# A change to a kernel

A Trainium2 kernel in raw Bass. Each change is traced through the code before it is run; then its result is given, and at the end why.

## The inputs

From the reference program:

~~~python
kernel_name = 'mk_recurrent_d2_jaxref_r8_718d5f'
~~~

The reference program's inputs, by name, type and shape:

~~~text
L0_attn_hidden_states: float32 [1, 1024, 256]
L0_attn_Wq: float32 [256, 2048]
L0_attn_bq: float32 [2048]
L0_attn_Wc: float32 [256, 1]
L0_attn_bc: float32 [1]
L0_attn_Wk: float32 [256, 128]
L0_attn_bk: float32 [128]
L0_attn_Wv: float32 [256, 128]
L0_attn_bv: float32 [128]
L0_attn_Wlk: float32 [256, 2048]
L0_attn_blk: float32 [2048]
L0_attn_Wlv: float32 [256, 2048]
L0_attn_blv: float32 [2048]
L0_attn_qn_w: float32 [128]
L0_attn_kn_w: float32 [128]
L0_attn_sink_k: float32 [16, 128]
L0_attn_sink_v: float32 [16, 128]
L0_attn_Wo: float32 [2048, 256]
L0_attn_bo: float32 [256]
L0_ffn_router_w: float32 [32, 256]
L0_ffn_gate_w: float32 [32, 96, 256]
L0_ffn_up_w: float32 [32, 96, 256]
L0_ffn_down_w: float32 [32, 256, 96]
L1_attn_Wq: float32 [2048, 256]
L1_attn_bq: float32 [2048]
L1_attn_Wk: float32 [512, 256]
L1_attn_bk: float32 [512]
L1_attn_Wv: float32 [512, 256]
L1_attn_bv: float32 [512]
L1_attn_Wo: float32 [256, 2048]
L1_attn_bo: float32 [256]
L1_attn_key_weights: float32 [32]
L1_ffn_weight: float32 [256, 256]
L1_ffn_lora_A: float32 [8, 16, 256]
L1_ffn_lora_B: float32 [8, 256, 16]
L1_ffn_router_w: float32 [8, 256]
~~~

## The kernel

This version passes the check below. Parts that the changes do not touch are left out, as marked.

~~~python
import numpy as np
import concourse.bass as bass
from concourse import mybir
from contextlib import ExitStack
F32 = mybir.dt.float32
BF16 = mybir.dt.bfloat16
FR = mybir.dt.float32r
I32 = mybir.dt.int32
U16 = mybir.dt.uint16
ALU = mybir.AluOpType
ACT = mybir.ActivationFunctionType
AX = mybir.AxisListType.X
P = 128
S = 1024
T = S // P
D = 256
KT = D // P
QKV = 384
H0, HD0, ROPE0, RB = 16, 128, 64, 16
C0 = S // RB
# ... lines 21 to 23 left out
E0, I0, TOP0 = 32, 96, 4
CH = 3
# ... lines 26 to 29 left out
E1, R1, TOP1 = 8, 16, 2
SCALING1 = 2.0
MAGIC = float(0x5F3759DF)
def ge(eng, sem, value):
    if not isinstance(value, int) or value > 0:
        eng.wait_ge(sem, value)
class Link:
    def __init__(self, eng, sem, base=0):
        self.eng, self.sem, self.count, self.base = eng, sem, 0, base
# ... lines 39 to 57 left out
def build(nc, din, dout):
    with ExitStack() as ctx:
        def allocator(stack):
            return lambda name, shape, dt=F32: stack.enter_context(nc.sbuf_tensor(name, shape, dt))
        sb = allocator(ctx)
# ... lines 63 to 69 stand in the diff
        WT = TMP[0:E0].rearrange("e a n -> e (a n)")
        ID = sb("ID", [P, P])
        IDB = sb("IDB", [P, P], BF16)
        MASK1 = sb("MASK1", [P, P], BF16)
        BOB = sb("BOB", [P, D])
        ST6 = sb("ST6", [P, T, 6])
        MV = sb("MV", [P, T, 2])
        SC = sb("SC", [P, 4, T])
        RWT = sb("RWT", [P, KT, E0 + E1])
        T8 = sb("T8", [P, T, 8])
        SM = sb("SM", [P, 3, T])
        SEL1 = sb("SEL1", [E1, P])
        layer0 = ctx.enter_context(ExitStack())
# ... lines 83 to 89 stand in the diff
        CW = sb0("CW", [P, KT, 2 * HD0 + 1])
        ENT = sb0("ENT", [P, KT, C0])
        CK = sb0("CK", [P, 2, C0 + 1])
# ... lines 93 to 102 stand in the diff
        S0T = TAB[:, :, 256:384]
        consts = sem("consts")
        loads = {}
# ... lines 106 to 112 stand in the diff
            turned = sem(f"{tag}_turned")
            copied = sem(f"{tag}_copied")
            with nc.Block() as block:
                if with_loads:
                    @block.sync
                    def _(sp):
                        sp.dma_start(X[:], din["x"].rearrange("(t p) d -> p t d", p=P)).then_inc(x_loaded, 16)
                        sp.dma_start(ID[:], din["ident"]).then_inc(x_loaded, 16)
                        load(sp, IDB[:].bitcast(U16), din["ident_b"])
                        load(sp, MASKS[:].bitcast(U16), din["mask0"])
                        load(sp, MASK1[:].bitcast(U16), din["mask1"])
                        load(sp, RWT[:], din["router_t"].rearrange("(k p) e -> p k e", p=P))
                        load(sp, CW[:], din["cw"].rearrange("(k p) e -> p k e", p=P))
                        load(sp, SKT[:], din["sink_k_t"])
                        load(sp, BOB[:], din["bo0"].partition_broadcast(P))
# ... lines 128 to 131 left out
                else:
                    @block.sync
                    def _(sp):
# ... lines 135 to 141 left out
                        sp.dma_start(C1T, din["cos1"].rearrange("(t p) d -> p t d", p=P)).then_inc(t1_loaded, 16)
                        sp.dma_start(S1T, din["sin1"].rearrange("(t p) d -> p t d", p=P)).then_inc(t1_loaded, 16)
                        sp.wait_ge(consts, 16 * loads["n"])
                @block.vector
                def _(dve):
# ... lines 147 to 157 left out
                    for t in range(T):
                        nc.vector.tensor_scalar(XN[:, t, :], X[:, t, :], MV[:, t, 0:1], SC[:, 1, t:t + 1],
                                                ALU.subtract, ALU.mult).then_inc(xn_ready, 1)
                @block.tensor
                def _(pe):
                    for t in range(T):
                        pe.wait_ge(xn_ready, t + 1)
                        ge(pe, copied, t - 3)
                        for k in range(KT):
                            ins = nc.tensor.transpose(PS[:, t % 4, k * P:(k + 1) * P],
                                                      XN[:, t, k * P:(k + 1) * P], ID[:])
                        ins.then_inc(turned, 1)
                @block.scalar
                def _(act):
                    for t in range(T):
                        act.wait_ge(turned, t + 1)
# ... lines 174 to 180 stand in the diff
            expd = sem(f"{tag}_exp")
            w_ready = sem(f"{tag}_w_ready")
# ... lines 183 to 185 left out
            n = T * E
            def buf(i):
                return LG[:, i, 0:n].rearrange("p (t e) -> p t e", e=E)
            def each(col):
                return col.unsqueeze(2).to_broadcast([P, T, E])
            if compress:
# ... lines 192 to 203 left out
                x_upper = sem("x_upper")
                act_order = sem("c_act_order")
            with nc.Block() as block:
                @block.tensor
                def _(pe):
# ... lines 209 to 220 left out
                    if compress:
# ... lines 222 to 227 left out
                        for k in range(KT):
                            ins = nc.tensor.matmul(PS[0:C0, 5, 0:2 * HD0], ENT[:, k, :], CW[:, k, 0:2 * HD0],
                                                   start=(k == 0), stop=(k == KT - 1))
                        ins.then_inc(c_kv, 1)
                        pe.wait_ge(c_key, 1)
                        nc.tensor.transpose(PS[:, 6, 0:C0], CKE[0:C0, 0:HD0], ID[0:C0, 0:C0]).then_inc(c_turn, 1)
                    pe.wait_ge(w_ready, 1)
                    for t in range(T):
                        ins = nc.tensor.transpose(PS[0:E, 1 + t // 4, (t % 4) * P:(t % 4 + 1) * P],
                                                  buf(5)[:, t, :], ID[:])
                    ins.then_inc(w_turned, 1)
                if compress:
# ... lines 240 to 254 stand in the diff
                @block.sync
                def _(sp):
                    if compress:
                        sp.dma_start(BCS[0:1, 0:1], din["bc"]).then_inc(bc_loaded, 16)
                        sp.dma_start(CKB[0:C0, :], din["cb"].partition_broadcast(C0)).then_inc(c_load, 16)
                        sp.dma_start(CKN[0:C0, :], din["kn"].partition_broadcast(C0)).then_inc(c_load, 16)
                        sp.dma_start(CCO[0:C0, :], din["cos_e"]).then_inc(c_load, 16)
                        sp.dma_start(CSI[0:C0, :], din["sin_e"]).then_inc(c_load, 16)
# ... lines 263 to 270 left out
                def _(dve):
                    v = nc.vector
                    if compress:
# ... lines 274 to 282 left out
                        v.tensor_tensor(row, row, small.unsqueeze(2).to_broadcast([1, C0, RB]),
                                        ALU.subtract).then_inc(c_max, 1)
# ... lines 285 to 295 left out
                    v.tensor_tensor(buf(6), buf(0), each(T8[:, :, 0]), ALU.subtract).then_inc(shifted, 1)
# ... lines 297 to 348 left out
        WG = BIG[:, o:o + 2 * KT * QKV].rearrange("p (s k n) -> p s k n", s=2, k=KT); o += 2 * KT * QKV
        WU = BIG[:, o:o + 2 * KT * QKV].rearrange("p (s k n) -> p s k n", s=2, k=KT); o += 2 * KT * QKV
        WD = BIG[:, o:o + 2 * CH * D].rearrange("p (s c n) -> p s c n", s=2, c=CH); o += 2 * CH * D
# ... lines 352 to 354 left out
        UN = 2 * CH
        w_loaded = [sem("moe_loaded_even"), sem("moe_loaded_odd")]
        pieces = []
        for c in range(CH):
# ... lines 359 to 364 left out
        def load_experts(sp, g, p):
            sp.dma_start(WG[:, p], din["gate_t"][:, bass.ds(g * QKV, QKV)]
                         .rearrange("(k p) n -> p k n", p=P)).then_inc(w_loaded[p], 16)
            sp.dma_start(WU[:, p], din["up_t"][:, bass.ds(g * QKV, QKV)]
# ... lines 369 to 374 stand in the diff
        CKB = BIG[:, o:o + 2 * HD0]; o += 2 * HD0
        CKN = BIG[:, o:o + HD0]; o += HD0
# ... lines 377 to 403 stand in the diff
        wn = BIG[:, o:o + 2 * HD0].rearrange("p (a d) -> p a d", a=2)
        with nc.Block() as block:
            @block.sync
            def _(sp):
                def step(g, p):
                    if not isinstance(g, int):
                        sp.wait_ge(w_split, g - 1)
                        load_experts(sp, g, p)
                        sp.wait_ge(h_ready, UN * (g - 1))
                    for c, a, b, e in pieces:
                        sp.dma_start(WX[a:b, p, c, :],
                                     wt_dram[bass.ds(g * EG + e, 1), :].to_broadcast([b - a, S])
                                     ).then_inc(wx_loaded[p], 16)
                step(0, 0)
                step(1, 1)
                sp.dma_start(tcos, din["cos0"].rearrange("(t p) d -> p t d", p=P)).then_inc(tab_loaded, 16)
                sp.dma_start(tsin, din["sin0"].rearrange("(t p) d -> p t d", p=P)).then_inc(tab_loaded, 16)
                sp.dma_start(wn[:, 0, :], din["qn"].partition_broadcast(P)).then_inc(tab_loaded, 16)
                sp.dma_start(wn[:, 1, :], din["kn"].partition_broadcast(P)).then_inc(tab_loaded, 16)
                with sp.Fori(2, GROUPS0 - 1, 2) as g:
# ... lines 424 to 430 stand in the diff
                    pe.wait_ge(h_split, v + 1)
                    for j in range(4):
                        t = 4 * n + j
                        for x, (h, w) in enumerate(((HUH, WDH), (HUH, WDL), (HUL, WDH))):
# ... lines 435 to 439 left out
                def step(g, p):
                    pe.wait_ge(w_split, g + 1)
                    for q in range(UN):
                        c, n = q // 2, q % 2
                        v = g * UN + q
                        for bank, (wh, wl), used, done in ((4, (WGH, WGL), g_used, g_done),
                                                           (5, (WUH, WUL), h_ready, u_done)):
                            ge(pe, used, v - 1)
                            for k in range(KT):
                                for x, (w, a) in enumerate(((wh, XH), (wh, XL), (wl, XH))):
                                    ins = nc.tensor.matmul(PS[:, bank + 2 * n, :], w[:, p, k, c * P:(c + 1) * P],
                                                           a[:, k, n * 512:(n + 1) * 512],
                                                           start=(k == 0 and x == 0), stop=(k == KT - 1 and x == 2))
                            ins.then_inc(done, 1)
                        if q >= 2:
                            down(v - 2, p, (q - 2) // 2, n, isinstance(g, int) and g == 0 and q < 4)
                        elif not (isinstance(g, int) and g == 0):
                            down(v - 2, 1 - p, CH - 1, n, False)
                step(0, 0)
                step(1, 1)
                with pe.Fori(2, GROUPS0 - 1, 2) as g:
                    step(g, 0)
                    step(g + 1, 1)
                down(GROUPS0 * UN - 2, 1, CH - 1, 0, False)
                down(GROUPS0 * UN - 1, 1, CH - 1, 1, False)
            @block.scalar
            def _(act):
# ... lines 467 to 476 stand in the diff
                    nc.scalar.activation(HUH[:, n, :], HU[:, n, :], ACT.Copy).then_inc(h_upper, 1)
                def step(g, p, last=False):
                    for q in range(UN):
                        v = g * UN + q
                        act.wait_ge(g_done, v + 1)
                        ge(act, h_ready, v - 1)
                        nc.scalar.activation(SG[:, q % 2, :], PS[:, 4 + 2 * (q % 2), :], ACT.Silu).then_inc(g_used, 1)
                        if q or not isinstance(g, int) or g:
# ... lines 485 to 491 stand in the diff
                    step(g, 0)
                    step(g + 1, 1)
# ... lines 494 to 501 left out
            def _(dve):
                def lower_units(v, n):
                    dve.wait_ge(h_upper, v + 1)
                    nc.vector.tensor_tensor(HUL[:, n, :], HU[:, n, :], HUH[:, n, :].bitcast(F32),
                                            ALU.subtract).then_inc(h_split, 1)
                def step(g, p):
                    dve.wait_ge(wx_loaded[p], (g - p) * (8 * len(pieces)) + 16 * len(pieces))
                    for q in range(UN):
                        v = g * UN + q
                        c, n = q // 2, q % 2
                        dve.wait_ge(g_used, v + 1)
                        nc.vector.tensor_tensor(SG[:, q % 2, :], SG[:, q % 2, :],
                                                WX[:, p, c, n * 512:(n + 1) * 512], ALU.mult).then_inc(hu_link, 1)
                        dve.wait_ge(hu_link, v + 1)
                        dve.wait_ge(u_done, v + 1)
                        ge(dve, h_split, v - 1)
                        nc.vector.tensor_tensor(HU[:, q % 2, :], SG[:, q % 2, :], PS[:, 5 + 2 * (q % 2), :],
                                                ALU.mult).then_inc(h_ready, 1)
                        if q or not isinstance(g, int) or g:
                            lower_units(v - 1, 1 - n)
                step(0, 0)
                step(1, 1)
                with dve.Fori(2, GROUPS0 - 1, 2) as g:
                    step(g, 0)
                    step(g + 1, 1)
                lower_units(GROUPS0 * UN - 1, 1)
# ... lines 528 to 539 stand in the diff
                pool.wait_ge(tab_loaded, 64)
                link(g_.tensor_scalar(wn[:, 0, :], wn[:, 0, :], float(HD0) ** -0.5, None, ALU.mult))
                for a in range(2):
                    g_.tensor_tensor(C0T[:, :, a * HD0:(a + 1) * HD0], tcos,
                                     wn[:, a:a + 1, :].to_broadcast([P, T, HD0]), ALU.mult)
                    for b in range(2):
                        g_.tensor_tensor(S0T[:, :, a * ROPE0 + 32 * b:a * ROPE0 + 32 * b + 32],
# ... lines 547 to 562 stand in the diff
        LS = sba("LS", [P, 8, 2])
# ... lines 564 to 575 stand in the diff
        CTXT = BIG[:].rearrange("p (h s) -> p h s", h=H0)
        Q0 = QKT[:, 0, :]
        K0 = QKT[:, 1, :]
        LAG_TURN, LAG_SCORES, LAG_TURN_P, LAG_VALUES = 1, 2, 4, 5
        B_PJ, B_QK, B_S, B_PT, B_CTX = 0, 2, 3, 5, 6
        def lagged(i, t, lag):
            return (i - 1, t - lag) if t >= lag else (i - 2, t + T - lag)
        def real(h, n):
            return not isinstance(h, int) or 0 <= h < n
# ... lines 585 to 606 stand in the diff
                    ge(pe, qkt_ready, T * h + t)
                    for a in range(2):
                        ins = nc.tensor.transpose(PS[:, B_QK, a * P:(a + 1) * P], ROT[:, t, a * P:(a + 1) * P], ID[:])
                    ins.then_inc(turned, 1)
                def scores(h, p, t):
# ... lines 612 to 614 left out
                    if t == 0:
                        pe.wait_ge(sink_k_set, h + 1)
                    nc.tensor.matmul(PS[:, b, 0:WIDTH0], IDB[:], MASK0[:, t, :], start=True, stop=False)
                    lo = 0 if t else P
                    nc.tensor.matmul(PS[:, b, lo:2 * P], Q0[:, t * P:(t + 1) * P],
                                     K0[:, (t - 1) * P + lo:(t + 1) * P], start=False, stop=False)
                    nc.tensor.matmul(PS[:, b, 2 * P:WIDTH0], Q0[:, t * P:(t + 1) * P], CK[:, p, :],
                                     start=False, stop=True).then_inc(scored, 1)
                def turn_p(h, t):
# ... lines 624 to 626 left out
                        nc.tensor.transpose(PS[:, B_PT, a * P:(a + 1) * P], PB[:, t % 2, a * P:(a + 1) * P], ID[:])
                    nc.tensor.transpose(PS[0:C0 + 1, B_PT, 2 * P:3 * P], PB[:, t % 2, 2 * P:WIDTH0],
                                        ID[:]).then_inc(p_turned, 1)
# ... lines 630 to 636 stand in the diff
                    for a in range(0 if t else 1, 2):
                        nc.tensor.matmul(out, RAW[:, p, t - 1 + a, 2 * HD0:3 * HD0], PT0[:, t % 2, a * P:(a + 1) * P],
                                         start=(a == (0 if t else 1)), stop=False)
                    nc.tensor.matmul(out, CV[:, p, :], PT0[0:C0 + 1, t % 2, 2 * P:3 * P],
                                     start=False, stop=True).then_inc(ctx_done, 1)
                def step(i, p):
                    for t in range(T):
                        if real(i, H0):
                            project(i, p, t)
                        h, u = lagged(i, t, LAG_TURN)
                        if real(h, H0):
                            turn(h, u)
                        h, u = lagged(i, t, LAG_SCORES)
                        if real(h, H0):
                            scores(h, 1 - p if t >= LAG_SCORES else p, u)
                        h, u = lagged(i, t, LAG_TURN_P)
                        if real(h, H0):
                            turn_p(h, u)
                        h, u = lagged(i, t, LAG_VALUES)
                        if real(h, H0):
                            values(h, 1 - p if t >= LAG_VALUES else p, u)
                step(0, 0)
                step(1, 1)
                with pe.Fori(2, H0 - 1, 2) as i:
# ... lines 661 to 664 left out
            @block.vector
            def _(dve):
# ... lines 667 to 677 stand in the diff
                    v.tensor_reduce(NRM[:, 0, f, :], TMP[:].rearrange("p a (t d) -> p a t d", t=4), AX,
                                    ALU.add).then_inc(sum_link, 1)
                    dve.wait_ge(sum_link, 2 * n + 1)
                    v.tensor_scalar(NRM[:, 0, f, :], NRM[:, 0, f, :], 1.0 / HD0, EPS_NORM, ALU.mult,
# ... lines 682 to 685 left out
                def rope(h, p, f):
# ... lines 687 to 690 left out
                    v.tensor_tensor(ROT[:, tt, 0:256], RAW[:, p, tt, 0:256], C0T[:, tt, :],
# ... lines 692 to 710 left out
                def copy_ctx(h, f):
                    dve.wait_ge(ctx_done, T * h + 4 * f + 4)
                    v.tensor_copy(CTXT[:, h, f * 512:(f + 1) * 512], PS[:, B_CTX + f, :]).then_inc(ctx_copied, 1)
                def step(i, p):
                    for t in range(T):
                        h, u = lagged(i, t, LAG_SCORES + 1)
                        if real(h, H0):
                            normalise(h, u)
                        if real(i, H0):
                            bias(i, p, t)
                        if t == 0 and real(i - 1, H0):
                            rope(i - 1, 1 - p, 0)
                        if t == 4 and real(i - 1, H0):
                            rope(i - 1, 1 - p, 1)
                        h, u = lagged(i, t, LAG_SCORES)
                        if real(h, H0):
                            maxima(h, u)
                        h, u = lagged(i, t, LAG_VALUES + 1)
                        if u % 4 == 3 and real(h, H0):
# ... lines 730 to 746 stand in the diff
                    ge(act, roped, n)
                    tt = slice(4 * f, 4 * f + 4)
                    for a in range(2):
                        ins = nc.scalar.activation(TMP[:, a, :].rearrange("p (t d) -> p t d", t=4),
                                                   RAW[:, p, tt, a * HD0:(a + 1) * HD0], ACT.Square)
                    ins.then_inc(squared, 1)
                def copy_qk(h, t):
                    act.wait_ge(turned, T * h + t + 1)
                    nc.scalar.activation(QKT[:, :, t * P:(t + 1) * P],
                                         PS[:, B_QK, 0:256].rearrange("p (a n) -> p a n", a=2),
                                         ACT.Copy).then_inc(qkt_ready, 1)
# ... lines 758 to 765 left out
                def copy_pt(h, t):
# ... lines 767 to 769 left out
                    lo = 0 if t else P
                    nc.scalar.activation(PT0[:, s, lo:2 * P], PS[:, B_PT, lo:2 * P], ACT.Copy)
                    nc.scalar.activation(PT0[0:C0 + 1, s, 2 * P:3 * P], PS[0:C0 + 1, B_PT, 2 * P:3 * P],
                                         ACT.Copy).then_inc(pt_ready, 1)
                def step(i, p):
                    for t in range(T):
                        h, u = lagged(i, t, LAG_TURN)
                        if real(h, H0):
                            copy_qk(h, u)
                        h, u = lagged(i, t, LAG_SCORES)
                        if real(h, H0):
                            exps(h, u)
                        h, u = lagged(i, t, LAG_TURN_P)
                        if real(h, H0):
# ... lines 784 to 796 stand in the diff
            def _(pool):
                g = nc.gpsimd
                def scale(h, p, f):
# ... lines 800 to 806 left out
                    for a in range(2):
                        ins = g.tensor_tensor(x[:, a], x[:, a], r.rearrange("p (a t) -> p a t", a=2)[:, a, :]
                                              .unsqueeze(2).to_broadcast([P, 4, HD0]), ALU.mult)
                    link(ins)
                    sw = TMP[:].rearrange("p a n -> p (a n)")[:, 0:512].rearrange("p (t a d) -> p t a d", t=4, a=2)
                    for a in range(2):
                        for b in range(2):
                            ins = g.tensor_tensor(sw[:, :, a, 32 * b:32 * b + 32],
# ... lines 815 to 828 stand in the diff
                    if real(i, H0):
                        sinks(i, p)
                        scale(i, p, 0)
                step(0, 0)
                step(1, 1)
                with pool.Fori(2, H0 - 1, 2) as i:
# ... lines 835 to 867 left out
                        v.tensor_tensor(X[:, t, :], X[:, t, :], TMP[:, t % 2, 0:D], ALU.add).then_inc(x_new, 1)
        output("out0", CTXT, [WO0[:, c, :] for c in range(H0)], False)
# ... lines 870 to 875 stand in the diff
        T1 = sb1("T1", [P, T, 2 * HD1])
        C1T, S1T = T1[:, :, 0:HD1], T1[:, :, HD1:2 * HD1]
        w1_loaded = [sem("w1_loaded_even"), sem("w1_loaded_odd")]
        t1_loaded = sem("t1_loaded")
        def load_group(sp, g, p):
            sp.dma_start(WR1[:, p], din["w1"][:, bass.ds(g * QKV, QKV)]
                         .rearrange("(k p) n -> p k n", p=P)).then_inc(w1_loaded[p], 16)
            sp.dma_start(BR1[:, p, :], din["b1"][bass.ds(g, 1), :].to_broadcast([P, QKV])
                         ).then_inc(w1_loaded[p], 16)
            sp.dma_start(KW[:, p, :], din["kw"][bass.ds(g, 1), :].to_broadcast([P, HPG])
                         ).then_inc(w1_loaded[p], 16)
        layer1_ffn = ctx.enter_context(ExitStack())
        sbf = allocator(layer1_ffn)
# ... lines 889 to 896 stand in the diff
        AXW = BIG[:, S:2 * S].rearrange("p (j n) -> p j n", j=2)
        with nc.Block() as block:
            @block.tensor
            def _(pe):
                for j in range(2):
                    ins = nc.tensor.matmul(PS[:, j, :], SEL1[:], WT[0:E1, j * 512:(j + 1) * 512], start=True, stop=True)
                ins.then_inc(f_wide, 1)
                for j in range(2):
                    for k in range(KT):
                        ins = nc.tensor.matmul(PS[:, 2 + j, :], F1[:, KT * D + k * P:KT * D + (k + 1) * P],
                                               XNT[:, k, j * 512:(j + 1) * 512], start=(k == 0), stop=(k == KT - 1))
                ins.then_inc(f_ax, 1)
                pe.wait_ge(f_axw, 2)
                for t in range(T):
# ... lines 911 to 914 left out
                    nc.tensor.matmul(PS[:, 4 + t % 4, 0:D], AXW[:, t // 4, (t % 4) * P:(t % 4 + 1) * P],
                                     F1[:, KT * D + KT * P:], start=False, stop=True).then_inc(f_sum, 1)
            @block.scalar
            def _(act):
                act.wait_ge(f_wide, 1)
                nc.scalar.activation(W16, PS[:, 0:2, :], ACT.Copy).then_inc(f_w, 1)
# ... lines 921 to 950 left out
        projected, biased, swapped = sem("projected1"), sem("biased1"), sem("swapped1")
# ... lines 952 to 964 left out
        B_PJ, B_O, B_M, B_ST, B_T = 0, 1, 2, 4, 7
# ... lines 966 to 994 left out
        with nc.Block() as block:
            @block.sync
            def _(sp):
                def step(i, p):
                    for hh in range(HPG):
                        n = HPG * i + hh
                        if hh == 0 and real(i + 1, G1) and not (isinstance(i, int) and i < 0):
                            load_group(sp, i + 1, 1 - p)
                        h, slot, _s, _g = head_at(i, p, hh, HEADS_MT)
                        if real(h, NHEAD):
                            sp.wait_ge(m_copied, h + 1)
                            sp.dma_start(QL[HD1:HD1 + 1, slot, :].bitcast(F32),
                                         MT[0:T, slot % 2, :].bitcast(F32)).then_inc(m_loaded, 16)
                        h, slot, _s, _g = head_at(i, p, hh, -1)
                        if real(h, NHEAD):
                            row = ROWS[sum_row(slot)]
                            sp.wait_ge(sum_copied, 2 * h + 2)
                            sp.dma_start(SR[:, 0, :], row).then_inc(sum_spread, 16)
                            sp.wait_ge(recip_done, h + 1)
                            sp.dma_start(recip_dram.rearrange("o (p c) -> (o p) c", p=P), SR[:, 1, :]
                                         ).then_inc(recip_stored, 16)
                            sp.wait_ge(recip_stored, 16 * h + 16)
                            sp.dma_start(ROWS[0:HD1, :], recip_dram.to_broadcast([HD1, S])
                                         ).then_inc(recip_loaded, 16)
# ... lines 1019 to 1025 left out
                sp.wait_ge(biased, T * G1)
# ... lines 1027 to 1031 left out
            def _(pe):
# ... lines 1033 to 1077 left out
                def project(g, p, t):
# ... lines 1079 to 1086 left out
                    ins.then_inc(projected, 1)
                def turn_k(g, b):
# ... lines 1089 to 1091 left out
                    else:
                        pe.wait_ge(biased, T * g + T)
# ... lines 1094 to 1108 left out
                def step(i, p):
                    for hh in range(HPG):
                        n = HPG * i + hh
                        for c in range(NC1):
                            if real(n, NHEAD):
                                scores(n, hh, p, c)
                            h, k, s, g = head_at(i, p, hh, HEADS_M)
                            if real(h, NHEAD):
                                maxima(h, k, s, g, c)
                            h, k, s, g = head_at(i, p, hh, HEADS_MT)
                            if c == SLOT_MT and real(h, NHEAD):
                                turn_maxima(h, k % 2)
                            h, k, s, g = head_at(i, p, hh, -1)
                            for piece in VALUES_LATE:
                                if c == 0 and real(h, NHEAD):
                                    values(h, s, piece)
                            for piece in VALUES.get(c, []):
                                if real(n, NHEAD):
                                    values(n, p, piece)
                            if hh == PJ_HH and real(i + 1, G1):
                                if c < T:
                                    project(i + 1, 1 - p, c)
                                if c in SLOT_K:
                                    turn_k(i + 1, SLOT_K.index(c))
                            h, k, s, g = head_at(i, p, hh, HEADS_Q)
                            if c in SLOT_Q and real(h, NHEAD):
                                turn_q(h, g, n, k, SLOT_Q.index(c), hh)
# ... lines 1136 to 1143 left out
            def _(dve):
# ... lines 1145 to 1155 left out
                def bias(g, p, t):
# ... lines 1157 to 1159 left out
                    dve.wait_ge(projected, T * g + t + 1)
                    bank = projection_bank(g, t)[0]
                    v.tensor_tensor(V1[:, p, t, 0:HD1], PS[:, bank, NQ + HD1:QKV], BR1[:, p, NQ + HD1:QKV], ALU.add)
                    v.tensor_tensor(RAW1[:, t % SWAPS, :], PS[:, bank, 0:NQ + HD1], BR1[:, p, 0:NQ + HD1],
                                    ALU.add).then_inc(biased, 1)
                def rope(g, t):
# ... lines 1166 to 1169 left out
                    dve.wait_ge(biased, n + 1)
# ... lines 1171 to 1177 left out
                def lower_k(g, p, b):
                    dve.wait_ge(k_upper, 4 * g + 2 * b + 2)
                    dst = slice(b * 512, b * 512 + 512)
                    v.tensor_tensor(KHL[HD1:P, p, dst], PS[HD1:P, B_PJ if b else B_T, :],
                                    KH[0:HD1, p, dst].bitcast(F32), ALU.subtract).then_inc(k_split, 1)
                def lower_q(h, slot, b):
                    dve.wait_ge(q_upper, 4 * h + 2 * b + 2)
                    dst = slice(b * 512, b * 512 + 512)
                    v.tensor_tensor(QL[0:HD1, slot, dst], PS[0:HD1, B_PJ if b else B_T, :],
                                    QH[0:HD1, slot, dst].bitcast(F32), ALU.subtract).then_inc(q_split, 1)
# ... lines 1188 to 1246 left out
            def _(act):
# ... lines 1248 to 1253 left out
                def copy_maxima(h, s):
                    act.wait_ge(m_turned, h + 1)
                    ge(act, m_loaded, 16 * (h - 1))
                    nc.scalar.activation(MT[:, s, :], PS[0:T, B_T, 0:P], ACT.Copy).then_inc(m_copied, 1)
                def copy_sums(n, hh, half):
                    act.wait_ge(o_done, 2 * n + half + 1)
                    ge(act, sum_spread, 16 * (n - 1))
                    nc.scalar.activation(ROWS[sum_row(hh), half * 512:half * 512 + 512], PS[HD1:HD1 + 1, B_O, :],
                                         ACT.Copy).then_inc(sum_copied, 1)
                def upper_k(g, p, b):
# ... lines 1264 to 1266 left out
                    nc.scalar.activation(KHL[0:HD1, p, dst], PS[HD1:P, bank, :], ACT.Copy).then_inc(k_upper, 1)
                    nc.scalar.activation(KH[0:HD1, p, dst], PS[HD1:P, bank, :], ACT.Copy).then_inc(k_upper, 1)
                def upper_q(h, slot, b):
                    ge(act, scored, NC1 * (h - HPG + 1))
                    act.wait_ge(q_turned, 2 * h + b + 1)
                    for rows in (slice(0, HD1), slice(HD1, P)):
                        nc.scalar.activation(QH[rows, slot, b * 512:b * 512 + 512], PS[0:HD1, B_PJ if b else B_T, :],
                                             ACT.Copy).then_inc(q_upper, 1)
                def step(i, p):
                    for hh in range(HPG):
                        n = HPG * i + hh
                        for c in range(NC1):
                            if real(n, NHEAD):
                                exps(n, c)
                            h, k, s, g = head_at(i, p, hh, HEADS_MT)
                            if c == SLOT_MT and real(h, NHEAD):
                                copy_maxima(h, k % 2)
                            h, k, s, g = head_at(i, p, hh, -1)
                            if c == SLOT_COPY[1] and real(h, NHEAD):
                                copy_sums(h, k, 1)
                            if c == SLOT_COPY[0] and real(n, NHEAD):
                                copy_sums(n, hh, 0)
                            if hh == PJ_HH and c in SLOT_K and real(i + 1, G1):
                                upper_k(i + 1, 1 - p, SLOT_K.index(c))
                            h, k, s, g = head_at(i, p, hh, HEADS_Q)
                            if c in SLOT_Q and real(h, NHEAD):
                                upper_q(h, k, SLOT_Q.index(c))
# ... lines 1294 to 1301 left out
            def _(pool):
                g_ = nc.gpsimd
                def scale_weights(g, p):
                    pool.wait_ge(w1_loaded[p], (g - p) * 24 + 48)
                    g_.tensor_tensor(KW[:, p, :], KW[:, p, :], KC[:], ALU.mult).then_inc(w1_link, 1)
# ... lines 1307 to 1311 left out
                def swap(g, t):
                    n = T * g + t
                    pool.wait_ge(biased, n + 1)
# ... lines 1315 to 1322 left out
                def step(g, p):
                    scale_weights(g, p)
                    for t in range(T):
                        swap(g, t)
# ... lines 1327 to 1389 left out
def kernel(**inputs):
# ... lines 1391 to 1395 left out
    arrays, din = {}, {}
    for name, a in layouts({k: _np.asarray(v) for k, v in inputs.items()}).items():
        arrays[f"in_{name}"] = a
        din[name] = nc.dram_tensor(f"in_{name}", a.shape, _mybir.dt.from_np(a.dtype), kind="ExternalInput").ap()
# ... lines 1400 to 1403 left out
~~~

## The check

Each version is built for the chip and then run in the instruction-level simulator with its race detector on. The run must end, and the outputs must be finite and agree with the reference within bounds. A version can fail by a data race, a semaphore race, a deadlock, NaN or inf, wrong values, a read of memory that it has not written, or a refusal by the build. The simulator fills memory that was never written with NaN and refuses most reads of bytes that still belong to an earlier tile.

## Change 1, to the kernel above

~~~diff
--- before.py
+++ after.py
@@ -63,7 +63,6 @@
         def sem(name):
             return ctx.enter_context(nc.semaphore(name))
         X = sb("X", [P, T, D])
-        XNT = sb("XNT", [P, KT, S])
         G = sb("G", [P, T, D])
         BIG = sb("BIG", [P, H0 * S])
         TMP = sb("TMP", [P, 2, 512])
@@ -83,7 +82,7 @@
         sb0 = allocator(layer0)
         TAB = sb0("TAB", [P, T, QKV])
         WO0 = sb0("WO0", [P, H0, D])
-        WR = sb0("WR", [P, 2, KT, QKV])
+        WR = sb0("WR", [P, KT, QKV])
         BR = sb0("BR", [P, 2, QKV])
         MASKS = sb0("MASKS", [P, T * WIDTH0], BF16)
         MASK0 = MASKS[:].rearrange("p (t n) -> p t n", t=T)
@@ -93,10 +92,8 @@
         CV = sb0("CV", [C0 + 1, 2, HD0])
         SKT = sb0("SKT", [P, H0])
         NC = sb0("NC", [P, 2, 8])
-        moe = ctx.enter_context(ExitStack())
-        sbm = allocator(moe)
-        XH = sbm("XH", [P, KT, S], FR)
-        XL = sbm("XL", [P, KT, S], FR)
+        XH = sb0("XH", [P, KT, S], FR)
+        XL = sb0("XL", [P, KT, S], FR)
         PS = ctx.enter_context(nc.psum_tensor("PS", [P, 8, 512], F32))
         wt_dram = nc.dram_tensor("routing_weights", (E0, S), F32, kind="Internal").ap()
         C0T = TAB[:, :, 0:256]
@@ -106,7 +103,7 @@
         def load(sp, dst, src):
             sp.dma_start(dst, src).then_inc(consts, 16)
             loads["n"] = loads.get("n", 0) + 1
-        def layer_norm(tag, XN, with_loads):
+        def layer_norm(tag, XN, XNT, with_loads):
             stats = sem(f"{tag}_stats_link")
             x_loaded = sem(f"{tag}_x_loaded")
             xn_ready = sem(f"{tag}_xn_ready")
@@ -174,7 +171,7 @@
                         nc.scalar.activation(XNT[:, :, t * P:(t + 1) * P],
                                              PS[:, t % 4, 0:D].rearrange("p (k n) -> p k n", k=KT),
                                              ACT.Copy).then_inc(copied, 1)
-        def route(tag, LG, e0, E, K, compress):
+        def route(tag, XNT, LG, e0, E, K, compress):
             logits = sem(f"{tag}_logits")
             order = sem(f"{tag}_select_link")
             shifted = sem(f"{tag}_shifted")
@@ -240,15 +237,18 @@
                     @block.gpsimd
                     def _(pool):
                         pool.wait_ge(x_upper, 1)
-                        nc.gpsimd.tensor_tensor(XL[:], XNT[:], XH[:].bitcast(F32), ALU.subtract)
+                        nc.gpsimd.tensor_tensor(XL[:], XNT, XH[:].bitcast(F32), ALU.subtract)
+                        lower_experts(pool, 0, 0)
                 @block.scalar
                 def _(act):
                     if compress:
-                        nc.scalar.activation(XH[:], XNT[:], ACT.Copy).then_inc(x_upper, 1)
+                        nc.scalar.activation(XH[:], XNT, ACT.Copy).then_inc(x_upper, 1)
                         act.wait_ge(c_max, 1)
                         nc.scalar.activation(MROW[0:1, 0:S], MROW[0:1, 0:S], ACT.Exp).then_inc(c_exp, 1)
                     act.wait_ge(shifted, 1)
                     nc.scalar.activation(LG[:, 6, 0:n], LG[:, 6, 0:n], ACT.Exp).then_inc(expd, 1)
+                    if compress:
+                        upper_experts(act, 0, 0)
                     act.wait_ge(w_turned, 1)
                     nc.scalar.activation(WT[0:E, :].rearrange("e (j n) -> e j n", j=2), PS[0:E, 1:3, :],
                                          ACT.Copy).then_inc(w_copied, 1)
@@ -369,6 +369,24 @@
                          .rearrange("(k p) n -> p k n", p=P)).then_inc(w_loaded[p], 16)
             sp.dma_start(WD[:, p], din["down_t"][bass.ds(g * QKV, QKV), :]
                          .rearrange("(c p) n -> p c n", p=P)).then_inc(w_loaded[p], 16)
+        moe = ctx.enter_context(ExitStack())
+        sbm = allocator(moe)
+        WGH, WGL = sbm("WGH", [P, 2, KT, QKV], FR), sbm("WGL", [P, 2, KT, QKV], FR)
+        WUH, WUL = sbm("WUH", [P, 2, KT, QKV], FR), sbm("WUL", [P, 2, KT, QKV], FR)
+        WDH, WDL = sbm("WDH", [P, 2, CH, D], FR), sbm("WDL", [P, 2, CH, D], FR)
+        HUH, HUL = sbm("HUH", [P, 2, 512], FR), sbm("HUL", [P, 2, 512], FR)
+        W_PARTS = ((WG, WGH, WGL), (WU, WUH, WUL), (WD, WDH, WDL))
+        w_upper, w_split = sem("moe_w_upper"), sem("moe_w_split")
+        def upper_experts(act, g, p):
+            act.wait_ge(w_loaded[p], (g - p) * 24 + 48)
+            for raw, hi, _lo in W_PARTS:
+                ins = nc.scalar.activation(hi[:, p], raw[:, p], ACT.Copy)
+            ins.then_inc(w_upper, 1)
+        def lower_experts(pool, g, p):
+            pool.wait_ge(w_upper, g + 1)
+            for raw, hi, lo in W_PARTS:
+                ins = nc.gpsimd.tensor_tensor(lo[:, p], raw[:, p], hi[:, p].bitcast(F32), ALU.subtract)
+            ins.then_inc(w_split, 1)
         MROW = BIG[:, o:o + S + P + C0]; o += S + P + C0
         CTM = BIG[:, o:o + S]; o += S
         CKE = BIG[:, o:o + 2 * HD0]; o += 2 * HD0
@@ -377,27 +395,27 @@
         CCO = BIG[:, o:o + HD0]; o += HD0
         CSI = BIG[:, o:o + ROPE0]; o += ROPE0
         BCS = BIG[:, o:o + 1]
-        wq_loaded = [sem("w0_loaded_even"), sem("w0_loaded_odd")]
+        w0_loaded = sem("w0_loaded")
         def load_head(sp, h, p):
-            sp.dma_start(WR[:, p], din["w0"][:, bass.ds(h * QKV, QKV)]
-                         .rearrange("(k p) n -> p k n", p=P)).then_inc(wq_loaded[p], 16)
+            if not isinstance(h, int) or h:
+                sp.wait_ge(w0_split, h)
+            sp.dma_start(WR[:], din["w0"][:, bass.ds(h * QKV, QKV)]
+                         .rearrange("(k p) n -> p k n", p=P)).then_inc(w0_loaded, 16)
+            if not isinstance(h, int):
+                sp.wait_ge(biased0, T * (h - 1))
             sp.dma_start(BR[:, p, :], din["b0"][bass.ds(h, 1), :].to_broadcast([P, QKV])
-                         ).then_inc(wq_loaded[p], 16)
+                         ).then_inc(w0_loaded, 16)
+        w0_upper, w0_split, biased0 = sem("w0_upper"), sem("w0_split"), sem("biased0")
         WX_COLS = WX.rearrange("p s c n -> p (s c n)")
-        layer_norm("ln0", WX_COLS[:, 0:T * D].rearrange("p (t n) -> p t n", t=T), True)
+        XNT0 = WX_COLS[:, 4096:4096 + KT * S].rearrange("p (k n) -> p k n", k=KT)
         LG0 = WX_COLS[:, T * D:T * D + 7 * T * E0].rearrange("p (b n) -> p b n", b=7)
-        route("r0", LG0, 0, E0, TOP0, True)
+        layer_norm("ln0", WX_COLS[:, 0:T * D].rearrange("p (t n) -> p t n", t=T), XNT0, True)
+        route("r0", XNT0, LG0, 0, E0, TOP0, True)
         g_done, u_done, g_used = sem("moe_gate_done"), sem("moe_up_done"), sem("moe_silu_done")
         hu_link, h_ready, h_used = sem("moe_hu_link"), sem("moe_h_ready"), sem("moe_h_used")
         h_upper, h_split = sem("moe_h_upper"), sem("moe_h_split")
-        w_upper, w_split = sem("moe_w_upper"), sem("moe_w_split")
         wx_loaded = [sem("moe_wx_loaded_even"), sem("moe_wx_loaded_odd")]
         tab_loaded, tab_link = sem("tab_loaded"), sem("tab_link")
-        WGH, WGL = sbm("WGH", [P, 2, KT, QKV], FR), sbm("WGL", [P, 2, KT, QKV], FR)
-        WUH, WUL = sbm("WUH", [P, 2, KT, QKV], FR), sbm("WUL", [P, 2, KT, QKV], FR)
-        WDH, WDL = sbm("WDH", [P, 2, CH, D], FR), sbm("WDL", [P, 2, CH, D], FR)
-        HUH, HUL = sbm("HUH", [P, 2, 512], FR), sbm("HUL", [P, 2, 512], FR)
-        W_PARTS = ((WG, WGH, WGL), (WU, WUH, WUL), (WD, WDH, WDL))
         o = 12800
         tcos = BIG[:, o:o + T * HD0].rearrange("p (t d) -> p t d", t=T); o += T * HD0
         tsin = BIG[:, o:o + T * ROPE0].rearrange("p (t d) -> p t d", t=T); o += T * ROPE0
@@ -424,7 +442,6 @@
                     step(g, 0)
                     step(g + 1, 1)
                 load_head(sp, 0, 0)
-                load_head(sp, 1, 1)
             @block.tensor
             def _(pe):
                 def down(v, p, c, n, first):
@@ -467,10 +484,7 @@
                 def upper_weights(g, p):
                     if not isinstance(g, int) or g >= 2:
                         act.wait_ge(h_used, UN * (g - 1))
-                    act.wait_ge(w_loaded[p], (g - p) * 24 + 48)
-                    for raw, hi, _lo in W_PARTS:
-                        ins = nc.scalar.activation(hi[:, p], raw[:, p], ACT.Copy)
-                    ins.then_inc(w_upper, 1)
+                    upper_experts(act, g, p)
                 def upper_units(v, n):
                     act.wait_ge(h_ready, v + 1)
                     ge(act, h_used, v - 1)
@@ -485,7 +499,6 @@
                             upper_units(v - 1, 1 - q % 2)
                         if q == 3 and not last:
                             upper_weights(g + 1, 1 - p)
-                upper_weights(0, 0)
                 step(0, 0)
                 step(1, 1)
                 with act.Fori(2, GROUPS0 - 3, 2) as g:
@@ -528,12 +541,6 @@
             @block.gpsimd
             def _(pool):
                 g_ = nc.gpsimd
-                def lower_weights(g, p):
-                    pool.wait_ge(w_upper, g + 1)
-                    for raw, hi, lo in W_PARTS:
-                        ins = g_.tensor_tensor(lo[:, p], raw[:, p], hi[:, p].bitcast(F32), ALU.subtract)
-                    ins.then_inc(w_split, 1)
-                lower_weights(0, 0)
                 for a, value in enumerate((-0.5, 1.5)):
                     g_.memset(NC[:, a, :], value)
                 link = Link(pool, tab_link)
@@ -547,16 +554,17 @@
                                          tsin[:, :, 32 * b:32 * b + 32],
                                          wn[:, a:a + 1, 32 * (1 - b):32 * (1 - b) + 32].to_broadcast([P, T, 32]),
                                          ALU.mult)
-                lower_weights(1, 1)
+                lower_experts(pool, 1, 1)
                 with pool.Fori(2, GROUPS0 - 1, 2) as g:
-                    lower_weights(g, 0)
-                    lower_weights(g + 1, 1)
+                    lower_experts(pool, g, 0)
+                    lower_experts(pool, g + 1, 1)
         moe.close()
         attention0 = ctx.enter_context(ExitStack())
         sba = allocator(attention0)
-        SVR = sba("SVR", [C0 + 1, H0 * HD0])
+        WRH = sba("WRH", [P, 2, KT, QKV], FR)
+        WRL = sba("WRL", [P, 2, KT, QKV], FR)
         RAW = sba("RAW", [P, 2, T, QKV])
-        ROT = sba("ROT", [P, T, QKV])
+        ROT = sba("ROT", [P, T, 2 * HD0])
         QKT = sba("QKT", [P, 2, S])
         NRM = sba("NRM", [P, 4, 2, 8])
         MX = sba("MX", [P, 8, 2])
@@ -564,12 +572,11 @@
         RS = sba("RS", [P, 8, 2])
         PB = sba("PB", [P, 2, WIDTH0])
         PT0 = sba("PT0", [P, 2, 3 * P])
-        svr_loaded = sem("sink_v_loaded")
-        projected, biased = sem("projected0"), sem("biased0")
+        projected, biased = sem("projected0"), biased0
         squared, summed, nrm_link, swapped = sem("squared0"), sem("summed0"), sem("norm0_link"), sem("swapped0")
         sum_link = sem("sum0_link")
         rope_link, roped, turned, qkt_ready = sem("rope0_link"), sem("roped0"), sem("turned0"), sem("qkt_ready0")
-        sink_k_set, sink_v_set = sem("sink_k_set"), sem("sink_v_set")
+        sink_k_set, sink_v_set = sem("sink_k_set"), [sem("sink_v_set_even"), sem("sink_v_set_odd")]
         scored, maxed, expd = sem("scored0"), sem("maxed0"), sem("expd0")
         recip_link, p_ready, p_turned, pt_ready = sem("recip0_link"), sem("p_ready0"), sem("p_turned0"), sem("pt_ready0")
         ctx_done, ctx_copied = sem("ctx_done0"), sem("ctx_copied0")
@@ -585,22 +592,30 @@
         with nc.Block() as block:
             @block.sync
             def _(sp):
-                def step(h, p):
-                    sp.wait_ge(biased, T * (h - 1))
-                    load_head(sp, h, p)
-                sp.dma_start(SVR[C0:C0 + 1, :], din["sink_v"]).then_inc(svr_loaded, 16)
+                def load_sink(h, p):
+                    if not isinstance(h, int) or h >= 2:
+                        sp.wait_ge(ctx_done, T * (h - 1))
+                    sp.dma_start(CV[C0:C0 + 1, p, :], din["sink_v"][:, bass.ds(h * HD0, HD0)]
+                                 ).then_inc(sink_v_set[p], 16)
+                load_head(sp, 1, 1)
+                load_sink(0, 0)
                 with sp.Fori(2, H0 - 1, 2) as h:
-                    step(h, 0)
-                    step(h + 1, 1)
+                    load_head(sp, h, 0)
+                    load_sink(h - 1, 1)
+                    load_head(sp, h + 1, 1)
+                    load_sink(h, 0)
+                load_sink(H0 - 1, 1)
             @block.tensor
             def _(pe):
                 def project(h, p, t):
                     if t == 0:
-                        pe.wait_ge(wq_loaded[p], (h - p) * 16 + 32)
+                        pe.wait_ge(w0_split, h + 1)
                     ge(pe, biased, T * h + t - 1)
                     for k in range(KT):
-                        ins = nc.tensor.matmul(PS[:, B_PJ + t % 2, 0:QKV], XNT[:, k, t * P:(t + 1) * P],
-                                               WR[:, p, k, :], start=(k == 0), stop=(k == KT - 1))
+                        for x, (a, w) in enumerate(((XH, WRH), (XH, WRL), (XL, WRH))):
+                            ins = nc.tensor.matmul(PS[:, B_PJ + t % 2, 0:QKV], a[:, k, t * P:(t + 1) * P],
+                                                   w[:, p, k, :], start=(k == 0 and x == 0),
+                                                   stop=(k == KT - 1 and x == 2))
                     ins.then_inc(projected, 1)
                 def turn(h, t):
                     pe.wait_ge(roped, 2 * h + (t // 4 + 1))
@@ -630,7 +645,7 @@
                 def values(h, p, t):
                     pe.wait_ge(pt_ready, T * h + t + 1)
                     if t == 0:
-                        pe.wait_ge(sink_v_set, h + 1)
+                        pe.wait_ge(sink_v_set[p], (h - p) * 8 + 16)
                     if t % 4 == 0:
                         ge(pe, ctx_copied, 2 * h + t // 4 - 1)
                     out = PS[:, B_CTX + t // 4, (t % 4) * P:(t % 4 + 1) * P]
@@ -667,11 +682,14 @@
                 v = nc.vector
                 def bias(h, p, t):
                     if t == 0:
-                        dve.wait_ge(wq_loaded[p], (h - p) * 16 + 32)
+                        dve.wait_ge(w0_loaded, 32 * h + 32)
                     ge(dve, ctx_done, T * (h - 2) + min(t + 2, T))
                     dve.wait_ge(projected, T * h + t + 1)
                     v.tensor_tensor(RAW[:, p, t, :], PS[:, B_PJ + t % 2, 0:QKV], BR[:, p, :],
                                     ALU.add).then_inc(biased, 1)
+                def lower_weights(h, p):
+                    dve.wait_ge(w0_upper, h + 1)
+                    v.tensor_tensor(WRL[:, p], WR[:], WRH[:, p].bitcast(F32), ALU.subtract).then_inc(w0_split, 1)
                 def square_sums(h, p, f):
                     n = 2 * h + f
                     dve.wait_ge(squared, n + 1)
@@ -730,17 +748,26 @@
                             copy_ctx(h, u // 4)
                         if t == 4 and real(i, H0):
                             square_sums(i, p, 0)
+                        if t == 6 and real(i + 1, H0):
+                            lower_weights(i + 1, 1 - p)
                         if t == 0 and real(i - 1, H0):
                             square_sums(i - 1, 1 - p, 1)
+                lower_weights(0, 0)
                 step(0, 0)
                 step(1, 1)
-                with dve.Fori(2, H0 - 1, 2) as i:
+                with dve.Fori(2, H0 - 3, 2) as i:
                     step(i, 0)
                     step(i + 1, 1)
+                step(H0 - 2, 0)
+                step(H0 - 1, 1)
                 step(H0, 0)
                 step(H0 + 1, 1)
             @block.scalar
             def _(act):
+                def upper_weights(h, p):
+                    act.wait_ge(w0_loaded, 32 * h + 32)
+                    ge(act, projected, T * (h - 1))
+                    nc.scalar.activation(WRH[:, p], WR[:], ACT.Copy).then_inc(w0_upper, 1)
                 def square(h, p, f):
                     n = 2 * h + f
                     act.wait_ge(biased, T * h + 4 * f + 4)
@@ -784,13 +811,18 @@
                             copy_pt(h, u)
                         if t == 3 and real(i, H0):
                             square(i, p, 0)
+                        if t == 4 and real(i + 1, H0):
+                            upper_weights(i + 1, 1 - p)
                         if t == 7 and real(i, H0):
                             square(i, p, 1)
+                upper_weights(0, 0)
                 step(0, 0)
                 step(1, 1)
-                with act.Fori(2, H0 - 1, 2) as i:
+                with act.Fori(2, H0 - 3, 2) as i:
                     step(i, 0)
                     step(i + 1, 1)
+                step(H0 - 2, 0)
+                step(H0 - 1, 1)
                 step(H0, 0)
                 step(H0 + 1, 1)
             @block.gpsimd
@@ -815,14 +847,9 @@
                                                   x[:, a, :, 32 * (1 - b):32 * (1 - b) + 32],
                                                   S0T[:, tt, a * ROPE0 + 32 * b:a * ROPE0 + 32 * b + 32], ALU.mult)
                     ins.then_inc(swapped, 1)
-                pool.wait_ge(svr_loaded, 16)
                 def sinks(h, p):
                     ge(pool, scored, T * (h - 1))
                     g.tensor_copy(CK[:, p, C0:C0 + 1], SKT[:, bass.ds(h, 1)]).then_inc(sink_k_set, 1)
-                    pool.wait_ge(sink_k_set, h + 1)
-                    ge(pool, ctx_done, T * (h - 1))
-                    g.tensor_copy(CV[C0:C0 + 1, p, :], SVR[C0:C0 + 1, bass.ds(h * HD0, HD0)]).then_inc(sink_v_set, 1)
-                    pool.wait_ge(sink_v_set, h + 1)
                 def step(i, p):
                     if real(i - 1, H0):
                         scale(i - 1, 1 - p, 1)
@@ -870,6 +897,7 @@
         attention0.close()
         layer0.close()
         sb1 = allocator(ctx)
+        XNT = sb1("XNT", [P, KT, S])
         WR1 = sb1("WR1", [P, 2, KT, QKV])
         BR1 = sb1("BR1", [P, 2, QKV])
         KW = sb1("KW", [P, 2, HPG])
@@ -889,8 +917,8 @@
         XN1 = sbf("XN1", [P, T, D])
         LG1 = sbf("LG1", [P, 7, T * E1])
         F1 = sbf("F1", [P, KT * D + KT * P + D])
-        layer_norm("ln1", XN1, False)
-        route("r1", LG1, E0, E1, TOP1, False)
+        layer_norm("ln1", XN1, XNT, False)
+        route("r1", XNT, LG1, E0, E1, TOP1, False)
         f_wide, f_w, f_ax, f_axw, f_sum, f_silu = (sem("f1_wide"), sem("f1_w"), sem("f1_ax"), sem("f1_axw"),
                                                    sem("f1_sum"), sem("f1_silu"))
         W16 = BIG[:, 0:S].rearrange("p (j n) -> p j n", j=2)
~~~

### Trace

**Step 1. Hunks in order.**
- Base: `XNT` (8192 B) leaves.
- layer0: `WR` loses its two slots; `XH`, `XL` move from `moe` to `sb0`.
- `layer_norm`, `route`: take `XNT` as an argument.
- `route`: pool gains `lower_experts(pool, 0, 0)`, ACT gains `upper_experts(act, 0, 0)`; the split buffers and `w_upper`, `w_split` are defined earlier.
- `load_head`: one semaphore `w0_loaded`, waits on `w0_split` and `biased0`.
- `XNT0` is a view of `WX_COLS`.
- MoE: first split removed; `load_head(sp, 1, 1)` moves.
- Attention 0: `SVR` removed, `WRH`/`WRL` added, `ROT` narrowed, sinks loaded by DMA, projection in three passes, DVE and ACT loops peeled.
- Layer 1: `XNT` allocated in `sb1`.

**Step 2. Does attention 0 fit?** Base: 8192+8192+65536+4096 = 86016; ID to SEL1 add 512+256+256+1024+192+64+128+320+256+96+512 = 3616, giving 89632. layer0, with `WIDTH0` = 321 (2P plus the 65 columns of `CK`): 12288+16384+3072+3072+5136+2056+512+520+1024+64+64+16384 = 60576. Attention: `WRH`+`WRL` 12288, `RAW` 24576, `ROT` 8192, `QKT` 8192, `NRM` 256, `MX`/`LS`/`RS` 192, `PB` 2568, `PT0` 3072, together 59336. The total is 209544 B. The Trainium skill's SBUF page gives about 208 KiB usable, so about 3,300 B remain; small per-tensor padding does not use that up. MoE is 150208+45056 = 195264.

**Step 3. Does `XNT0` fit in `WX` without overlap?** WG, WU and WD take 1536 columns each, 4608 in all. `WX` has 2·3·1024 = 6144 columns, ending at 10752. `MROW` follows the remaining left-out views; the later `o = 12800` agrees with two 1024-column buffers after `WX`. Inside `WX`: XN is 0:2048, LG0 2048:3840, XNT0 4096:6144. These are disjoint, and the last ends exactly at the limit.

**Step 4. Is XNT0 overwritten while still needed?** The MoE `step(0, 0)` and `step(1, 1)` DMAs write all of `WX`, in a later Block. Attention formerly read `XNT` in `project`; it now reads `(XH, WRH), (XH, WRL), (XL, WRH)`. `XH` and `XL` are in `sb0`, so `moe.close()` does not free them. The layer-1 name `XNT` is bound before `layer_norm("ln1", XN1, XNT, False)` writes it. No printed late layer-0 read remains.

**Step 5. Can the early expert split hang the route block?** ACT order: Exp with `expd`, then `upper_experts`, then `w_turned`. PE's `w_ready` comes from DVE, which needs `expd`, already issued. `upper_experts` waits `w_loaded[0]` ≥ 48. The issuing line of `load_experts(sp, 0, 0)` is among the lines left out; the MoE steps 0 and 1 do not issue it, so it precedes that block. If it stood behind a wait on `w_copied` there would be a cycle, but no printed line shows that. Pool waits `w_upper` ≥ 1, incremented by ACT's third copy; the strict FIFO of ScalarE covers the first two. In MoE PE waits `w_split` ≥ 1, and ACT's first split there is g=1 at q==3, giving `w_upper` 2. Counts stay in line.

**Step 6. Head weight loads.** `load_head(0,0)` brings `w0_loaded` to 32. ACT `upper_weights(0,0)` waits 32, DVE `lower_weights(0,0)` waits `w0_upper` 1, then `w0_split` is 1. SP `load_head(1,1)` waits `w0_split` 1 before overwriting `WR`; both reads are over. Could increments of head 1 meet head 0's wait? They are issued only after that wait has passed. Head 1 ends at 64. For h=2: `w0_split` ≥ 2, then `biased0` ≥ 8 before BR slot 0, last read by head 0. For h=15: `w0_split` ≥ 15, `biased0` ≥ 112, heads 0 to 13. Each wait needs the full sum of both DMAs, as the DMA page requires.

**Step 7. Are `WRH` and `WRL` reused too early?** `upper_weights(i+1, 1-p)` waits `projected` ≥ T·i. At i=5 that is 40, heads 0 to 4, so head 4, the last user of slot 0, is finished. `WRL` is written after `w0_upper`, hence after the same wait. `project(6, 0)` waits `w0_split` ≥ 7. Ordered both ways.

**Step 8. Does that chain close on itself?** In step i, DVE at t=6 needs ACT at t=4. ACT there needs `w0_loaded` 32(i+2), hence `w0_split` ≥ i+1 from DVE step i−1 and `biased0` ≥ T·i, also from step i−1. SP before `load_head(i+1)` has `load_sink(i-1)`, waiting `ctx_done` ≥ T·(i−2), heads 0 to i−3. PE finishes values for head i−3 in step i−1, at t=4. ACT's `exps` and `copy_pt` at t≤4 need PE and DVE only at or before t=4. `project(i+1, 0)` follows PE step i, whose work does not wait on the new split. No cycle.

**Step 9. Loop ends.** DVE and ACT `Fori(2, H0 - 3, 2)` run i=2 to 12, then Python steps 14 and 15; `real(16, 16)` is false, so no split of head 16. Inside, head 14 is the highest prepared; step 14 prepares 15. PE still runs 2 to 14 in pairs.

**Step 10. Sinks.** SP loads 0, then 1,2 at h=2, up to 13,14 at h=14, then 15. `load_sink(h-1, 1)` at h=2 waits for 0. Slot reuse waits T·(h−1), heads through h−2. PE waits `(h - p) * 8 + 16`: 16 for heads 0 and 1, 32 for 2 and 3, 128 for 14 and 15. One DMA per head increments its parity semaphore, and the next of that parity follows `ctx_done`. Removed pool waits guarded Pool's copy from `SVR` into `CV`, now gone; `CK` keeps `ge(pool, scored, T * (h - 1))`, and PE keeps `sink_k_set` ≥ h+1.

**Step 11. Legality and values.** `WRH` is a ScalarE fp32r copy and `WRL` a VectorE subtraction, SBUF to SBUF, matching shapes [P, KT, QKV]; the pattern equals `HUH`/`HUL`. The matmul has fp32r on both sides and 384 columns, in one bank; start on the first and stop on the sixth. Only the low·low product is dropped, which is small. `ROT` columns 256:384 appear in no printed access; the rope lines left out cannot be checked.

**Step 12. Weighing.** No fault follows from the printed lines. The riskiest new access is the overwrite of the single `WR`, closed by `sp.wait_ge(w0_split, h)`. Remaining doubt lies in the margin of about 3,300 B and the unseen expert load. The forecast is a pass.

Verdict before the run: it passes the check (chance of passing: 80 in 100).

### Result

The version passed the check.

## Why change 1 passed

A near version failed with a semaphore race:

~~~text
SemaphoreRace: PE (I-2003) waits for semaphore $159 sink_v_set >= 16, which can be met by SP (I-1805) (incremented it to 16) and also by SP (I-1832) (incremented it to 32): on hardware the wait may pass after either.
~~~

From that version to this one:

~~~diff
--- before.py
+++ after.py
@@ -577,5 +577,5 @@
         sum_link = sem("sum0_link")
         rope_link, roped, turned, qkt_ready = sem("rope0_link"), sem("roped0"), sem("turned0"), sem("qkt_ready0")
-        sink_k_set, sink_v_set = sem("sink_k_set"), sem("sink_v_set")
+        sink_k_set, sink_v_set = sem("sink_k_set"), [sem("sink_v_set_even"), sem("sink_v_set_odd")]
         scored, maxed, expd = sem("scored0"), sem("maxed0"), sem("expd0")
         recip_link, p_ready, p_turned, pt_ready = sem("recip0_link"), sem("p_ready0"), sem("p_turned0"), sem("pt_ready0")
@@ -597,5 +597,5 @@
                         sp.wait_ge(ctx_done, T * (h - 1))
                     sp.dma_start(CV[C0:C0 + 1, p, :], din["sink_v"][:, bass.ds(h * HD0, HD0)]
-                                 ).then_inc(sink_v_set, 16)
+                                 ).then_inc(sink_v_set[p], 16)
                 load_head(sp, 1, 1)
                 load_sink(0, 0)
@@ -646,5 +646,5 @@
                     pe.wait_ge(pt_ready, T * h + t + 1)
                     if t == 0:
-                        pe.wait_ge(sink_v_set, 16 * h + 16)
+                        pe.wait_ge(sink_v_set[p], (h - p) * 8 + 16)
                     if t % 4 == 0:
                         ge(pe, ctx_copied, 2 * h + t // 4 - 1)
~~~

The likeliest place to break was the new sink loads. `load_sink(0, 0)` has no `ctx_done` wait, and `load_sink(h - 1, 1)` at h=2 waits for T·0 = 0, so the row DMAs of heads 0 and 1 can be in flight together.

In the near version both added 16 to one `sink_v_set`, and PE waited `16 * h + 16`, which is 16 for head 0. The message says that wait can be met by SP (I-1805), reaching 16, or SP (I-1832), reaching 32. SP issues the load of head 0 first and that of head 1 next, so these are the loads of heads 0 and 1.

Now `.then_inc(sink_v_set[p], 16)` separates them, and PE waits `(h - p) * 8 + 16`: 16, 16, 32, 32, up to 128. Within one parity, `sp.wait_ge(ctx_done, T * (h - 1))` holds head 2 until `ctx_done` is 8. Head 0's values are then finished, and they follow PE's wait for 16. Head 3 likewise waits for 16, after head 1.

The rule comes from the message, and the Trainium skill's DMA page agrees: one semaphore per in-flight slot, because another DMA's partial completions can fill the count before the data has landed. In the near version PE could so read `CV` early on a chip (not run).

The trace in hindsight. Step 10 decided it: "the next of that parity follows ctx_done", with waits of 16, 32 and 128, all of which recount. It did not say that the loads of heads 0 and 1 overlap, and step 12 named the `WR` overwrite as the riskiest access instead.

Step 6's answer covers ACT's wait on `w0_loaded`. It leaves out the wait in `bias`, which DVE reaches after `lower_weights`, possibly with the next head's load already issued. That is harmless: DVE has already been ordered after count 32h+32 through `w0_upper`.

Steps 3, 5 and 11 rested partly on left-out lines. The pass settles, for the build and simulator, the margin of about 3,300 B, the unseen expert load and the narrower `ROT`.

To carry over. When a preloaded buffer is replaced by per-head DMAs into two slots, check whether the loads of both slots can be in flight at once. If so, and a wait is to count one slot's load alone, each slot needs its own semaphore, and its next load's increment must be ordered after the consumer's wait or after the increments which that wait counted.
